# A change to a kernel

A Trainium2 kernel in raw Bass. Each change is traced through the code before it is run; then its result is given, and at the end why.

## The inputs

From the reference program:

~~~python
kernel_name = 'mk_xattn_ffn_d4_seqx_r8_9ecff3'
~~~

The reference program's inputs, by name, type and shape:

~~~text
x: float32 [16, 64, 128]
ctx_1024: float32 [16, 64, 128]
fside_1x16xSxS2_0: float32 [1, 16, 64, 64]
mask_BxS2_if0: int32 [16, 64]
mask_Bx1xSxS2_ik1: int32 [16, 1, 64, 64]
L0_xattn_Wq: float32 [128, 128]
L0_xattn_bq: float32 [128]
L0_xattn_Wk: float32 [128, 128]
L0_xattn_bk: float32 [128]
L0_xattn_Wv: float32 [128, 128]
L0_xattn_bv: float32 [128]
L0_xattn_Wo: float32 [128, 128]
L0_xattn_bo: float32 [128]
L0_ffn_gate_w: float32 [128, 8]
L0_ffn_gate_b: float32 [8]
L0_ffn_rw1: float32 [8, 128, 256]
L0_ffn_rb1: float32 [8, 256]
L0_ffn_rw2: float32 [8, 128, 256]
L0_ffn_rb2: float32 [8, 256]
L0_ffn_rw3: float32 [8, 256, 128]
L0_ffn_rb3: float32 [8, 128]
L0_ffn_sw1: float32 [2, 128, 256]
L0_ffn_sb1: float32 [2, 256]
L0_ffn_sw2: float32 [2, 128, 256]
L0_ffn_sb2: float32 [2, 256]
L0_ffn_sw3: float32 [2, 256, 128]
L0_ffn_sb3: float32 [2, 128]
L1_xattn_wqg: float32 [128]
L1_xattn_bqg: float32 [128]
L1_xattn_wkg: float32 [128]
L1_xattn_bkg: float32 [128]
L1_xattn_wvg: float32 [128]
L1_xattn_bvg: float32 [128]
L1_xattn_wql: float32 [128]
L1_xattn_bql: float32 [128]
L1_xattn_wkl: float32 [128]
L1_xattn_bkl: float32 [128]
L1_xattn_wvl: float32 [128]
L1_xattn_bvl: float32 [128]
L1_xattn_wp: float32 [128]
L1_xattn_bp: float32 [128]
L1_ffn_weight_q: int8 [128, 128]
L1_ffn_weight_scale: float32 [128]
L1_ffn_bias: float32 [128]
L2_xattn_Wk: float32 [128, 128]
L2_xattn_bk: float32 [128]
L2_xattn_Wv: float32 [128, 128]
L2_xattn_bv: float32 [128]
L2_xattn_Wq: float32 [128, 128]
L2_xattn_bq: float32 [128]
L2_xattn_Woff: float32 [80, 128]
L2_xattn_boff: float32 [80]
L2_xattn_Wo: float32 [128, 128]
L2_xattn_bo: float32 [128]
L2_ffn_scores: float32 [512, 8]
L2_ffn_expert_weights: float32 [512, 2]
L2_ffn_expert_indices: int32 [512, 2]
L2_ffn_w1: float32 [8, 128, 512]
L2_ffn_w2: float32 [8, 512, 128]
L2_ffn_bias: float32 [128]
L3_xattn_W_q: float32 [128, 128]
L3_xattn_b_q: float32 [128]
L3_xattn_W_k: float32 [128, 128]
L3_xattn_b_k: float32 [128]
L3_xattn_W_v: float32 [128, 128]
L3_xattn_b_v: float32 [128]
L3_xattn_W_o: float32 [128, 128]
L3_xattn_b_o: float32 [128]
L3_ffn_w_gate: float32 [384, 128]
L3_ffn_w_up: float32 [384, 128]
L3_ffn_w_down: float32 [128, 384]
~~~

## The kernel

This version passes the check below. Parts that the changes do not touch are left out, as marked.

~~~python
from contextlib import ExitStack
import numpy as np
import concourse.bass as bass
from concourse import mybir
P = 128
B, S, D = 16, 64, 128
T = B * S
NT = T // P
H, HD = 16, 8
NK = 5
NE, NSH, TOPK, FH = 8, 2, 2, 256
T2 = 512
# ... lines 13 to 27 left out
NC_EXP = len(COLS)
# ... lines 29 to 31 left out
NQ = NE + NSH
ACT_BLOCKS = (1, 4, 7)
C_ID = 0
# ... lines 35 to 60 left out
        for h2 in range(2):
# ... lines 62 to 75 left out
def over(ap, axis, n):
    wide = ap.unsqueeze(axis)
    shape = list(wide.shape)
    shape[axis] = n
    return wide.broadcast_to(shape)
def build(nc, A, out):
    ctx = ExitStack()
    with ctx:
        def sb(name, shape, dt=F32):
            return ctx.enter_context(nc.sbuf_tensor(name, shape, dt))
        def sem(name):
            return ctx.enter_context(nc.semaphore(name))
        V, G, PE, AC = nc.vector, nc.gpsimd, nc.tensor, nc.scalar
# ... lines 89 to 93 left out
        x_tm = sb("x_tm", [P, NT, D])
        h_tm = sb("h_tm", [P, NT, D])
        h_fm = sb("h_fm", [P, T])
        ctx_fm = sb("ctx_fm", [P, T])
# ... lines 98 to 105 left out
        ps = ctx.enter_context(nc.psum_tensor("ps", [P, 8, 512], F32))
        def row(name):
            return rows[:, ROWS.index(name), :]
        def col(name):
            i = COLS.index(name)
            return cols[:, i:i + 1]
        def mat(name):
            return mats[:, MATS.index(name), :]
        ident = const[:, C_ID:C_ID + P]
        dve_chain, pool_chain = sem("dve_chain"), sem("pool_chain")
        chained = {"dve": 0, "pool": 0}
        def dve_link(ins):
            chained["dve"] += 1
            ins.then_inc(dve_chain, 1)
            V.wait_ge(dve_chain, chained["dve"])
# ... lines 121 to 124 left out
        def pool_link(ins):
            chained["pool"] += 1
            ins.then_inc(pool_chain, 1)
            G.wait_ge(pool_chain, chained["pool"])
        x_in, const_in, ctxf_in, rest_in = [sem("x_in0"), sem("x_in1")], sem("const_in"), sem("ctxf_in"), sem("rest_in")
        cols_in, rows0_in = sem("cols_in"), sem("rows0_in")
        REST = 16 * 11
        moe0_in = sem("moe0_in")
        x_done = sem("x_done")
# ... lines 134 to 140 left out
        block = ctx.enter_context(nc.Block())
        first_mats = 4
        mats0_in = sem("mats0_in")
# ... lines 144 to 164 left out
        def _(act):
            act.dma_start(mats[:, 0:first_mats], A["mats"][:, 0:first_mats]).then_inc(mats0_in, 16)
            act.dma_start(ctx_fm[:], A["ctx_fm"]).then_inc(ctxf_in, 16)
        cleared = sem("cleared")
        TABLE_SET, V4_CLEAR, KV_CLEAR, V4_CLEAR_AGAIN = 1, 2, 3, 4
        table = sb("table", [P, 2])
        @block.gpsimd
        def _(pool):
            G.memset(table[:], 1.0).then_inc(cleared, 1)
            G.memset(v4[:], 0.0).then_inc(cleared, 1)
# ... lines 175 to 177 left out
        n_sub, n_fm = [0], [0]
        stat_ready, std_ready, tr_ready = sem("var"), sem("std"), sem("hT")
        shift_ready, h_first, h_rest = sem("shift"), sem("h_first"), sem("h_rest")
        shift = sb("shift", [P, NT])
        ON_DVE = 5
        def tile_stats(j):
            return V.bn_stats(stats[:, j, :], x_tm[:, j, :])
        def layernorm(feature_major=True, between=None):
# ... lines 186 to 245 left out
        class HalfNorm:
# ... lines 247 to 252 left out
            def moments(self, dve):
                for j in self.tiles:
                    ins = V.bn_aggr(mv[:, j, :], stats[:, j, :])
                dve_link(ins)
                V.tensor_scalar(rstd[:, self.cols], mv[:, self.cols, 1], EPS, None, ALU.add).then_inc(half_var, 1)
            def root(self, act):
                AC.activation(table[:, 1:2], table[:, 0:1], ACT.Sqrt)
                act.wait_ge(half_var, self.m + 1)
                AC.activation(rstd[:, self.cols], rstd[:, self.cols], ACT.Sqrt).then_inc(half_std, 1)
            def factors(self, dve):
                dve.wait_ge(half_std, self.m + 1)
                dve_link(V.reciprocal(rstd[:, self.cols], rstd[:, self.cols]))
                V.scalar_tensor_tensor(out=shift[:, self.cols], in0=mv[:, self.cols, 0], scalar=-1.0,
                                       in1=rstd[:, self.cols], op0=ALU.mult, op1=ALU.mult).then_inc(half_shift, 1)
# ... lines 267 to 272 left out
            def apply_on_dve(self, dve, tiles):
                for i in tiles:
                    j = 4 * self.k + i
                    V.tensor_scalar(h_tm[:, j, :], x_tm[:, j, :], mv[:, j, 0:1], rstd[:, j:j + 1],
                                    ALU.subtract, ALU.mult).then_inc(half_h, 1)
            def wait(self, eng):
                eng.wait_ge(half_h, 4 * self.m + 4)
            def turn(self, pe, bank):
                self.wait(pe)
                for i in range(4):
                    ins = PE.transpose(ps[:, bank, P * i:P * i + P], h_tm[:, 4 * self.k + i, :], ident)
                ins.then_inc(half_hT, 1)
            def keep_turned(self, act, bank):
                act.wait_ge(half_hT, self.m + 1)
                AC.activation(h_fm[:, 512 * self.k:512 * self.k + 512], ps[:, bank, :], ACT.Copy).then_inc(half_hfm, 1)
            def wait_turned(self, eng):
                eng.wait_ge(half_hfm, self.m + 1)
        def all_stats(tiles=range(NT)):
            for j in tiles:
                ins = tile_stats(j)
            dve_link(ins)
        def wait_h_tm(eng):
            eng.wait_ge(h_first, n_sub[0])
            eng.wait_ge(h_rest, 2 * n_sub[0])
        def wait_h_fm(eng, half=1):
            eng.wait_ge(hf_ready, 2 * n_fm[0] - 1 + half)
        k_fm = sb("k_fm", [P, T])
        q_fm = sb("q_fm", [P, T])
        o_fm = sb("o_fm", [P, T])
        SCALE = 1.0 / float(np.sqrt(np.float32(HD)))
        kx = kexp[:].rearrange("p (b h k) -> p b h k", b=B, h=4)
        vx = v4[:].rearrange("p (b c m) -> p b c m", b=B, c=8)
        l2buf = sb("l2buf", [P, 8192])
        bqs = sb("bqs", [P, 2])
        wp_twice = sb("wp_twice", [P, 1])
        bias = arena[:, 8192:9216]
        masks = arena[:, 9216:9728].bitcast(I32).rearrange("p (j k) -> p j k", j=NT)
# ... lines 310 to 323 stand in the diff
                nonf = nonf.bitcast(I32)
                for at in range(0, width, step):
                    v = t[:, at:at + step]
# ... lines 327 to 331 left out
            def expand_keys(dve):
                dve.wait_ge(k_sb, 2)
                for k in range(2):
                    src = over(k_fm[:, 512 * k:512 * k + 512].rearrange("p (b k) -> p b k", b=8), 2, 4)
                    hm = over(over(const[:, C_HM:C_HM + 4], 2, S), 1, 8)
                    ins = V.tensor_tensor(kx[:, 8 * k:8 * k + 8], src, hm, ALU.mult)
                ins.then_inc(kx_ready, 1)
# ... lines 339 to 346 stand in the diff
                if half == 1:
                    V.sem_inc(v_sb, 1)
            def guard_keys(dve):
# ... lines 350 to 357 stand in the diff
                    c0 = (par * 2 + h2) * HD
                    for g in range(4):
                        src = vdup[r, g].rearrange("p b (c h d) -> p b c h d", c=4, h=4)[:, :, :, par * 2 + h2, :]
# ... lines 361 to 404 stand in the diff
                      beside_dve=nothing):
            if masked:
                kx_ready, vx_ready, bq_ok, guard = prepared
            else:
                kx_ready, vx_ready, bq_ok, v_sb = prepared
            s = lambda name: sem(f"{layer}_{name}")
# ... lines 411 to 910 left out
        def _(sp):
            for i, name in enumerate(("w_gate", "w_up")):
                sp.dma_start(wn[:, 3 * i:3 * i + 3, :], A[name].rearrange("(c p) i -> p c i", p=P)).then_inc(rest_in, 16)
            sp.dma_start(wn[:, 6:9, :], A["w_down"].rearrange("p (c i) -> p c i", c=3)).then_inc(rest_in, 16)
# ... lines 915 to 925 left out
        def _(pool):
            pool.wait_ge(scales_ok, 1)
            pool_link(G.tensor_tensor(blocks, blocks, over(winv[:], 2, 32), ALU.mult))
            pool_link(G.tensor_scalar(blocks, blocks, MAGIC, -MAGIC, ALU.add, ALU.add))
            G.tensor_tensor(blocks, blocks, over(wsc[:], 2, 32), ALU.mult).then_inc(wq_ok, 1)
        mask_sb = sb("mask_sb", [P, NT, S], I32)
# ... lines 932 to 940 left out
        def _(sp):
            sp.dma_start(wq8[:], A["wq8"]).then_inc(rest_in, 16)
            sp.dma_start(l2buf[:, 0:26 * P], A["picks"]).then_inc(rest_in, 16)
            for b in range(2):
                sp.dma_start(mask_sb[S * b:S * b + S],
                             A["mask"].rearrange("(j b) s -> b j s", b=2)[b].partition_broadcast(S)).then_inc(rest_in, 16)
# ... lines 947 to 1087 left out
            def _(pool):
                for i in range(2):
                    pool.wait_ge(dve_chain, max_marks[i])
                    G.tensor_tensor(at[:, i], at[:, i], over(m32[:, i], 2, 32), ALU.subtract).then_inc(sub_ok, 1)
# ... lines 1092 to 1104 left out
        l3_keys = (sem("L3_k_ps"), sem("L3_k_sb"))
        def int8_linear(n):
# ... lines 1107 to 1175 left out
            def _(act):
                keys_values_l2_blocks(act, (2, 3), 0)
                act.wait_ge(xT_ps, 1)
                AC.activation(xT, ps[:, 4, :].bitcast(BF16), ACT.Copy).then_inc(xT_ok, 1)
# ... lines 1180 to 1184 left out
        def deformable(n):
            s = lambda name: sem(f"def_{name}")
            q_ps, q_sb, qt_ps, qt_ok, qx_ok = s("q_ps"), s("q_sb"), s("qt_ps"), s("qt"), s("qx")
            off_ps, parts_ok, parts1_ok, mv_ps, ix_ok = s("off_ps"), s("parts0"), s("parts1"), s("moved_ps"), s("ix")
            bc_ps, half_ok, ramp_ok, near_ok = s("bc_ps"), s("half"), s("ramp"), s("near")
            smp_ps, smp_ok, turned = s("sampled_ps"), s("sampled"), s("turned")
            cx_ok = s("ctx_sb")
            v_ok, prod_ok, sc_ok, e_ok, p_ok, c_ok, cT_ps, cT_ok, y_ps = (
                s("sv"), s("prod"), s("scores"), s("exp"), s("weights"), s("ctx"), s("ctxT_ps"), s("ctxT"), s("y"))
            off_sb, edge_ps, edge_ok = s("off_sb"), s("edge_ps"), s("edge")
            kvc = kexp[:].rearrange("p (j h m) -> p j h m", j=NT, h=H)
# ... lines 1196 to 1220 stand in the diff
                return c in ACT_BLOCKS
            def on_act(m):
                return len(ACT_BLOCKS) * (m // 10) + sum(c <= m % 10 for c in ACT_BLOCKS)
# ... lines 1224 to 1227 left out
            def _(pe):
# ... lines 1229 to 1238 left out
                pe.wait_ge(l3_keys[1], 2)
                for j in range(NT):
                    for b in range(2):
                        c = (j // 2) * 256 + P * b
# ... lines 1243 to 1277 stand in the diff
                AC.activation(warm, const[:, C_BIAS1:C_BIAS1 + 1], ACT.Exp)
                for k in range(2):
                    act.wait_ge(q_ps, k + 1)
                    AC.activation(q_fm[:, 512 * k:512 * k + 512], ps[:, 6 + k, :], ACT.Identity,
                                  bias=col("L2_xattn_bq")).then_inc(q_sb, 1)
                for g in range(2):
                    act.wait_ge(off_ps, g + 1)
                    AC.activation(off[g], ps[:, 2 + g, :], ACT.Identity,
                                  bias=cols[:, NC_EXP + 4 * NQ + g:NC_EXP + 4 * NQ + g + 1]).then_inc(off_sb, 1)
                    if g == 0:
                        for k in range(2):
                            act.wait_ge(l3_keys[0], k + 1)
                            AC.activation(k_fm[:, 512 * k:512 * k + 512], ps[:, k, :], ACT.Identity,
                                          bias=col("L3_xattn_b_k")).then_inc(l3_keys[1], 1)
            def positions(eng, E, link, g, pairs, done):
# ... lines 1293 to 1296 left out
                eng.wait_ge(off_sb, g + 1)
                eng.wait_ge(scales_ok, 2)
# ... lines 1299 to 1314 left out
                link(E.tensor_copy(parts[g][:, 0, c], o))
                link(E.tensor_tensor(t, o, parts[g][:, 0, c], ALU.subtract))
                E.tensor_scalar(o, o, S - 0.5, S + 0.5, ALU.max, ALU.min)
# ... lines 1318 to 1342 stand in the diff
                dve.wait_ge(qt_ps, 1)
                for c in range(4):
                    src = ps[:, c // 2, 256 * (c % 2):256 * (c % 2) + 256].rearrange("p (b h d) -> p h b d", b=2, h=H)
# ... lines 1346 to 1351 stand in the diff
                    hg, half = units[u]
                    m = 10 * u + c
# ... lines 1354 to 1362 left out
                def sample(w):
# ... lines 1364 to 1367 left out
                    if w >= 1:
                        pe.wait_ge(smp_ok, w)
# ... lines 1370 to 1376 left out
                def turn(w):
                    pe.wait_ge(smp_ok, w + 1)
                    if w >= 1:
                        pe.wait_ge(prod_ok, w)
                        pe.wait_ge(v_ok, w)
# ... lines 1382 to 1388 left out
                pe.wait_ge(ix_ok, 1)
# ... lines 1390 to 1392 left out
                for w in range(NW + 2):
                    if w in MOVE_STEPS[1:]:
                        move(pe, MOVE_STEPS.index(w))
                    if w in EDGE_STEPS:
# ... lines 1397 to 1404 stand in the diff
                        turn(w - 2)
                    for c in chunks(w)[3:]:
# ... lines 1407 to 1435 stand in the diff
                    if u >= 2:
                        act.wait_ge(smp_ps, 2 * (u - 1))
                    AC.activation(hat_rows(u, c), ps[:, m % 3, :], ACT.Relu).then_inc(half_ok, 1)
                def other_side(u, c):
                    m = 10 * u + c
                    act.wait_ge(half_ok, on_act(m))
                    AC.activation(hat_rows(u, c), hat_rows(u, c), ACT.Relu, bias=one, scale=-1.0).then_inc(ramp_ok, 1)
                def exponentials(hg):
                    act.wait_ge(sc_ok, hg + 1)
                    AC.activation(sc[:, hg % 2], sc[:, hg % 2], ACT.Exp).then_inc(e_ok, 1)
                def to_sbuf(w):
                    act.wait_ge(smp_ps, w + 1)
                    if w >= 2:
                        act.wait_ge(turned, w - 1)
# ... lines 1450 to 1461 stand in the diff
                for c in ACT_BLOCKS:
                    other_side(0, c)
                for w in range(NW + 2):
# ... lines 1465 to 1479 left out
                    if w % 4 == 2 and w // 4 + 1 < 4:
# ... lines 1481 to 1499 stand in the diff
                    m = 10 * u + c
                    dve.wait_ge(bc_ps, m + 1)
                    if u >= 2:
                        dve.wait_ge(smp_ps, 2 * (u - 1))
                    V.tensor_scalar(hat_rows(u, c), ps[:, m % 3, :], 0.0, 1.0, ALU.max, ALU.min).then_inc(near_ok, 1)
                def hat(u, c):
# ... lines 1506 to 1542 stand in the diff
                for w in range(NW + 2):
                    for c in chunks(w)[:2]:
# ... lines 1545 to 1553 left out
                    if w == 1:
                        wait_h_tm(dve)
                        dve_link(V.tensor_tensor(x_tm[:], x_tm[:], over(row("L2_xattn_bo"), 1, NT), ALU.add))
                    if w % 4 == 1 and w >= 5:
# ... lines 1558 to 1575 stand in the diff
        m2w1 = weights[:, 0:4096].rearrange("p (e f) -> p e f", e=NE)
# ... lines 1577 to 1593 stand in the diff
                    eq = over(idf[:, :, k], 2, NE)
                    ins = V.tensor_tensor(g2[:, :, k, :], eq, over(const[:, C_IOTA:C_IOTA + NE], 1, 4), ALU.is_equal)
                dve_link(ins)
                for k in range(TOPK):
# ... lines 1598 to 1607 stand in the diff
                        dve.wait_ge(y_added, e)
                    for j in range(4):
                        ins = V.scalar_tensor_tensor(out=x_tm[:, j], in0=ps[:, 4 + e % 2, P * j:P * j + P],
# ... lines 1611 to 1615 left out
                for j in range(4):
                    ins = tile_stats(j)
                dve_link(ins)
# ... lines 1619 to 1638 stand in the diff
                                            m2w2[:, e, k, :], start=(k == 0), stop=(k == 3))
                    ins.then_inc(y_ps, 1)
                up(0)
                for e in range(NE):
# ... lines 1643 to 1648 stand in the diff
                    if e >= 2:
                        act.wait_ge(y_ps, e - 1)
# ... lines 1651 to 1655 left out
        def _(sp):
            sp.wait_ge(x_done, 4)
            sp.dma_start(m2w1, A["moe2_w1"]).then_inc(moe2_in, 16)
            sp.dma_start(m2w2, A["moe2_w2"]).then_inc(moe2_in, 16)
            sp.dma_start(idx[:], A["moe2_idx"]).then_inc(moe2_in, 16)
# ... lines 1661 to 1694 stand in the diff
                V.tensor_scalar(tmp, bias, 0.0, 1e4, ALU.max, ALU.min)
# ... lines 1696 to 1700 left out
            if e in (4, 5, 6):
                if e == 6:
                    dve.wait_ge(l3[1], 4)
# ... lines 1704 to 1713 stand in the diff
            s = lambda name: sem(f"ffn3_{name}")
            col_ok, all_ps, scale_ok = s("max_cols"), s("max_all"), s("scale")
            x_ok, mm_ps, gm_ok, g_ok, sig_ok, st_ok, up_ok, gt_ok, o_ok, y_ps = (
                s("x"), s("products"), s("gate_magic"), s("gate"), s("sigmoid"), s("sigmoid_t"), s("up"),
                s("rounded"), s("out"), s("y"))
            banks = (0, 1, 2, 3, 4, 5, 6, 0, 1, 2, 3, 4)
# ... lines 1720 to 1732 left out
            X, GT, UP, GS, OUT = range(5)
# ... lines 1734 to 1736 left out
            def _(pe):
                pe.wait_ge(x_done, n)
                stay_busy(pe, 3, 0)
# ... lines 1740 to 1899 left out
        def _(sp):
            for k in range(2):
                sp.wait_ge(halves_done, k + 1)
                sp.dma_start(out.rearrange("(j p) d -> p j d", p=P)[:, 4 * k:4 * k + 4], x_tm[:, 4 * k:4 * k + 4])\
                    .then_inc(out_done, 16)
            sp.wait_ge(out_done, 32)
# ... lines 1906 to 1957 left out
~~~

## The check

Each version is built for the chip and then run in the instruction-level simulator with its race detector on. The run must end, and the outputs must be finite and agree with the reference within bounds. A version can fail by a data race, a semaphore race, a deadlock, NaN or inf, wrong values, a read of memory that it has not written, or a refusal by the build. The simulator fills memory that was never written with NaN and refuses most reads of bytes that still belong to an earlier tile.

## Change 1, to the kernel above

~~~diff
--- before.py
+++ after.py
@@ -310,14 +310,13 @@
         seen = arena[:, 9728:10240].rearrange("p (j k) -> p j k", j=NT)
         seen_scale = arena[:, 7168:7680].rearrange("p (j k) -> p j k", j=NT)
         seen_bias = l2buf[:].rearrange("p (j h k) -> p j h k", j=NT, h=H)
-        def keys_values(n, layer, wk, wv, bq, bk, bv, masked, work, banks, ready, keys=None):
-            s = lambda name: sem(f"{layer}_{name}")
-            k_ps, k_sb = keys or (s("k_ps"), s("k_sb"))
+        def last_keys_values(work, banks, keys):
+            s = lambda name: sem(f"L3_{name}")
+            k_ps, k_sb = keys
             kx_ready = s("kx")
             v_ps, v_sb, vx_ready, bq_ok = s("v_ps"), s("v_sb"), s("vx"), s("bq")
             vdup = work[:, 0:2048].rearrange("p (i b e) -> p i b e", i=4, b=4)
             scratch = [work[:, 1024 * i:1024 * i + 1024] for i in range(2, 5)]
-            nb = len(banks)
             def guard(t, width, scratch):
                 step = min(width, 1024)
                 tmp, tmp2, nonf = [v[:, 0:step] for v in scratch]
@@ -339,8 +338,8 @@
             def evacuate(dve, g):
                 dve.wait_ge(rest_in, REST)
                 dve.wait_ge(v_ps, g + 1)
-                V.tensor_tensor(vdup[:, g], ps[:, banks[g % nb], :].rearrange("p (b e) -> p b e", b=4),
-                                over(row(bv), 1, 4), ALU.add).then_inc(v_sb, 1)
+                V.tensor_tensor(vdup[:, g], ps[:, banks[g % 2], :].rearrange("p (b e) -> p b e", b=4),
+                                over(row("L3_xattn_b_v"), 1, 4), ALU.add).then_inc(v_sb, 1)
             def guard_values(dve, half):
                 dve.wait_ge(v_sb, 4)
                 guard(vdup[:, 2 * half:2 * half + 2].rearrange("p i b e -> p (i b e)"), 1024, scratch)
@@ -350,8 +349,8 @@
                 dve.wait_ge(k_sb, 2)
                 guard(k_fm[:], T, scratch)
             def spread_values(act, parts=range(4)):
-                act.wait_ge(v_sb, 5 if masked else 4)
-                act.wait_ge(cleared, V4_CLEAR_AGAIN if masked else V4_CLEAR)
+                act.wait_ge(v_sb, 5)
+                act.wait_ge(cleared, V4_CLEAR_AGAIN)
                 for part in parts:
                     h2, par = part // 2, part % 2
                     r = slice(64 * h2, 64 * h2 + 64)
@@ -361,44 +360,21 @@
                         dst = vx[r, 4 * g:4 * g + 4].rearrange("p b (c t) m -> p b c t m", t=2)[:, :, :, par, c0:c0 + HD]
                         ins = AC.activation(dst, src, ACT.Copy)
                     ins.then_inc(vx_ready, 1)
-            @block.tensor
-            def _(pe):
-                ready(pe)
-                if layer == "L0":
-                    pe.wait_ge(ctxf_in, 16)
-                    pe.wait_ge(mats0_in, 16)
-                else:
-                    pe.wait_ge(rest_in, REST)
-                for k in range(0 if keys else 2):
-                    PE.matmul(ps[:, 6 + k, :], mat(wk), ctx_fm[:, 512 * k:512 * k + 512],
-                              start=True, stop=True).then_inc(k_ps, 1)
-                if not keys:
-                    pe.wait_ge(k_sb, 2)
-                for g in range(4):
-                    if g >= nb:
-                        pe.wait_ge(v_sb, g - nb + 1)
-                    for b in range(4):
-                        for h2 in range(2):
-                            ins = PE.matmul(ps[64 * h2:64 * h2 + 64, banks[g % nb], 128 * b:128 * b + 128],
-                                            ctx_fm[:, (4 * g + b) * S:(4 * g + b + 1) * S], mat(wv),
-                                            start=True, stop=True)
-                    ins.then_inc(v_ps, 1)
-            @block.scalar
-            def _(act):
-                ready(act)
-                act.wait_ge(cols_in, 16)
-                for k in range(0 if keys else 2):
-                    act.wait_ge(k_ps, k + 1)
-                    AC.activation(k_fm[:, 512 * k:512 * k + 512], ps[:, 6 + k, :], ACT.Identity,
-                                  bias=col(bk)).then_inc(k_sb, 1)
+            def values(pe, g):
+                if g == 1:
+                    pe.wait_ge(x_done, 5)
+                if g >= 2:
+                    pe.wait_ge(v_sb, g - 1)
+                for b in range(4):
+                    for h2 in range(2):
+                        ins = PE.matmul(ps[64 * h2:64 * h2 + 64, banks[g % 2], 128 * b:128 * b + 128],
+                                        ctx_fm[:, (4 * g + b) * S:(4 * g + b + 1) * S], mat("L3_xattn_W_v"),
+                                        start=True, stop=True)
+                ins.then_inc(v_ps, 1)
             @block.vector
             def _(dve):
-                ready(dve)
-                dve.wait_ge(const_in, 16)
-                dve.wait_ge(cols_in, 16)
-                V.tensor_scalar(bqs[:, int(masked):int(masked) + 1], col(bq), 1.0 if masked else SCALE, None,
-                                ALU.mult).then_inc(bq_ok, 1)
-            return (kx_ready, vx_ready, bq_ok, guard), (evacuate, guard_keys, expand_keys, guard_values, spread_values, v_sb)
+                V.tensor_scalar(bqs[:, 1:2], col("L3_xattn_b_q"), 1.0, None, ALU.mult).then_inc(bq_ok, 1)
+            return (kx_ready, vx_ready, bq_ok, guard), (values, evacuate, guard_keys, expand_keys, guard_values, spread_values)
         def nothing(eng, t):
             pass
         def attention(n, layer, wq, wo, bo, prepared, masked, bm_ready=None, beside_pe=nothing, beside_act=nothing,
@@ -1196,25 +1172,26 @@
             hats = arena[:].rearrange("p (i r c) -> p i r c", i=2, r=20)
             qt = v4[:, 64:1088].rearrange("p (i h b d) -> p i h b d", i=4, h=H, b=2)
             cxn = v4[:, 1088:2112].rearrange("p (i g c) -> p i g c", i=4, g=4)
-            cx = l2buf[:, 2560:3584].rearrange("p (i b c) -> p i b c", i=4, b=2)
+            late_cx = l2buf[:, 2560:3072].rearrange("p (i b c) -> p i b c", i=2, b=2)
             smp = l2buf[:, 2560:3840].rearrange("p (i k c) -> p i k c", i=2, k=NK)
             prod = v4[:, 2112:2752].rearrange("p (i r c) -> p i r c", i=2, c=16)
             sc = v4[:, 2752:2752 + 320].rearrange("p (i r b) -> p i r b", i=2, b=2)
             mx = v4[:, 3072:3104]
             rs = v4[:, 3104:3136]
             warm = v4[:, 0:1]
-            edge = h_tm[:].rearrange("p j d -> p (j d)")[:, 0:640].rearrange("p (g i c) -> p g i c", g=4, i=4)
+            edge = mask_sb[:].rearrange("p j k -> p (j k)")[:, 0:480].bitcast(F32).rearrange("p (g i c) -> p g i c", g=3, i=4)
             spread_rows = const[:, C_SPREAD:C_SPREAD + 16 * NK]
             spare = ctx_tm[:].rearrange("p j d -> p (j d)")
-            off = [l2buf[:, 5632:6144], spare[:, 0:512]]
-            t1 = [l2buf[:, 6144:6656], spare[:, 512:1024]]
+            off = [o_fm[:, 512:1024], spare[:, 0:512]]
+            t1 = [o_fm[:, 0:512], spare[:, 512:1024]]
             parts = [v.bitcast(BF16).rearrange("p (i c) -> p i c", i=3) for v in (l2buf[:, 3840:4608], v4[:, 3136:3904])]
             ixm = l2buf[:, 4608:5632].bitcast(BF16).rearrange("p (g c) -> p g c", g=4)
             qx = l2buf[:, 0:2560].rearrange("p (i r c) -> p i r c", i=2, c=16)
             sv = l2buf[:, 5632:8192].rearrange("p (i r c) -> p i r c", i=2, c=16)
             turned_ps = ps[:, 6:8, :].rearrange("p k c -> p (k c)")[:, 0:NK * P]
             turned_rows = turned_ps.rearrange("p (r c) -> p r c", c=32)
-            units = [(hg, half) for hg in range(4) for half in range(2)]
+            units = [(hg, half) for half in range(2) for hg in range(4)]
+            early_cx = spare[:, 512:1024].rearrange("p (i b c) -> p i b c", i=2, b=2)
             one = const[:, C_IOTA + 1:C_IOTA + 2]
             qscale = 1.0 / float(np.sqrt(HD))
             def is_act(c):
@@ -1243,35 +1220,43 @@
                         ins = PE.matmul(ps[S * (j % 2):S * (j % 2) + S, c // 512, c % 512:c % 512 + P],
                                         h_fm[:, P * j + S * b:P * j + S * b + S], mat("L2_xattn_Wq"), start=True, stop=True)
                 ins.then_inc(qt_ps, 1)
-            MOVES = ((0, slice(0, 256)), (0, slice(256, 512)), (1, slice(0, 512)), (2, slice(0, 512)), (3, slice(0, 512)))
-            MOVE_STEPS = (None, 0, 1, 5, 7)
-            def move(pe, k):
-                hg, c = MOVES[k]
-                if k == 3:
-                    pe.wait_ge(edge_ok, 1)
-                if k >= 1:
-                    pe.wait_ge(ix_ok, k)
-                    pe.wait_ge(parts1_ok, 1 if hg < 2 else 2)
+            MOVE_STEPS = (None, 0, 1, 3, 5, 7, 9, 11)
+            def moved(u):
+                hg, half = units[u]
+                return hg, slice(256 * half, 256 * half + 256)
+            def move(pe, u):
+                hg, c = moved(u)
+                edges = sum(step < MOVE_STEPS[u] for step in EDGE_STEPS) if u else 0
+                if edges:
+                    pe.wait_ge(edge_ok, edges)
+                if u >= 1:
+                    pe.wait_ge(ix_ok, u)
+                if u >= 2:
+                    pe.wait_ge(parts1_ok, (1, 2, 3)[max(u // 2 - 1, 0)])
                 for i in range(3):
                     ins = PE.matmul(ps[:, 3, c], picks_b[:, 20 + 3 * (hg % 2) + i, :], parts[hg // 2][:, i, c],
                                     start=(i == 0), stop=(i == 2))
                 ins.then_inc(mv_ps, 1)
-            EDGE_STEPS = (1, 9)
+            EDGE_STEPS = (2, 4, 8, 12)
             def turn_edge(pe, g):
-                pe.wait_ge(ix_ok, (3, 5)[g])
-                pe.wait_ge(parts1_ok, g + 1)
-                for i in range(4):
-                    ins = PE.matmul(ps[:, 3, 80 * i:80 * i + 80], off[g][:, P * i:P * i + P], spread_rows,
+                pe.wait_ge(ix_ok, 1 + sum(step < EDGE_STEPS[g] for step in MOVE_STEPS[1:]))
+                if g >= 1:
+                    pe.wait_ge(parts1_ok, g)
+                for i in range(2):
+                    j = 2 * (g // 2) + i
+                    ins = PE.matmul(ps[:, 3, 80 * i:80 * i + 80], off[g % 2][:, P * j:P * j + P], spread_rows,
                                     start=True, stop=True)
                 ins.then_inc(edge_ps, 1)
             def keep_edge(act, g):
                 act.wait_ge(edge_ps, g + 1)
-                AC.activation(edge[:, 2 * g:2 * g + 2].rearrange("p g i c -> p i g c"),
-                              ps[:, 3, 0:320].rearrange("p (i g c) -> p i g c", i=4, g=2), ACT.Identity,
+                if g >= 3:
+                    act.wait_ge(p_ok, g - 2)
+                AC.activation(edge[:, g % 3].rearrange("p (h i) c -> p i h c", h=2),
+                              ps[:, 3, 0:160].rearrange("p (i h c) -> p i h c", i=2, h=2), ACT.Identity,
                               bias=const[:, C_LAST:C_LAST + 1], scale=-0.5).then_inc(edge_ok, 1)
-            def keep_positions(act, k):
-                hg, c = MOVES[k]
-                act.wait_ge(mv_ps, k + 1)
+            def keep_positions(act, u):
+                hg, c = moved(u)
+                act.wait_ge(mv_ps, u + 1)
                 AC.activation(ixm[:, hg, c], ps[:, 3, c], ACT.Identity, bias=const[:, C_BIAS1:C_BIAS1 + 1]).then_inc(ix_ok, 1)
             @block.scalar
             def _(act):
@@ -1318,25 +1303,33 @@
                 link(E.tensor_copy(parts[g][:, 1, c], t))
                 E.tensor_tensor(parts[g][:, 2, c], t, parts[g][:, 1, c], ALU.subtract).then_inc(done, 1)
             NW = 2 * len(units)
+            moe2_bias = []
             def chunks(w):
                 return list(range(5 * (w % 2), 5 * (w % 2) + 5)) if w // 2 + 1 < len(units) else []
             def hat_rows(u, c):
                 return hats[:, u % 2, 2 * c:2 * c + 2, :].rearrange("p r c -> p (r c)")
-            def weigh(eng, E, link, hg):
-                eng.wait_ge(p_ok, hg + 1)
-                eng.wait_ge(v_ok, 4 * hg + 4)
-                values = sv[:, hg % 2].rearrange("p r (b d) -> p (r b) d", b=2)
-                link(E.tensor_tensor(values, values, over(sc[:, hg % 2].rearrange("p r b -> p (r b)"), 2, HD), ALU.mult))
-                by_k = sv[:, hg % 2].rearrange("p (i k h) c -> p i k (h c)", i=4, k=NK)
+            def weigh(eng, E, link, g):
+                eng.wait_ge(p_ok, g + 1)
+                eng.wait_ge(v_ok, 4 * g + 4)
+                values = sv[:, g % 2].rearrange("p r (b d) -> p (r b) d", b=2)
+                link(E.tensor_tensor(values, values, over(sc[:, g % 2].rearrange("p r b -> p (r b)"), 2, HD), ALU.mult))
+                by_k = sv[:, g % 2].rearrange("p (i k h) c -> p i k (h c)", i=4, k=NK)
                 link(E.tensor_tensor(by_k[:, :, 0:2], by_k[:, :, 0:2], by_k[:, :, 2:4], ALU.add))
                 link(E.tensor_tensor(by_k[:, :, 0], by_k[:, :, 0], by_k[:, :, 1], ALU.add))
-                E.tensor_tensor(cxn[:, :, hg], by_k[:, :, 0], by_k[:, :, 4], ALU.add).then_inc(c_ok, 1)
+                E.tensor_tensor(cxn[:, 2 * (g // 2):2 * (g // 2) + 2, 2 * (g % 2):2 * (g % 2) + 2].rearrange("p i h c -> p h i c"),
+                                by_k[:, :, 0].rearrange("p (h i) c -> p h i c", h=2),
+                                by_k[:, :, 4].rearrange("p (h i) c -> p h i c", h=2), ALU.add).then_inc(c_ok, 1)
             @block.gpsimd
             def _(pool):
+                positions(pool, G, pool_link, 1, slice(0, 4), parts1_ok)
                 positions(pool, G, pool_link, 0, slice(4, 8), parts1_ok)
-                positions(pool, G, pool_link, 1, slice(0, 8), parts1_ok)
-                for hg in range(3):
-                    weigh(pool, G, pool_link, hg)
+                positions(pool, G, pool_link, 1, slice(4, 8), parts1_ok)
+                weigh(pool, G, pool_link, 0)
+                pool.wait_ge(p_ok, 1)
+                pool_link(G.tensor_tensor(x_tm[:, 4:NT], x_tm[:, 4:NT], over(row("L2_ffn_bias"), 1, 4), ALU.add))
+                moe2_bias.append(chained["pool"])
+                for g in range(1, 3):
+                    weigh(pool, G, pool_link, g)
             @block.vector
             def _(dve):
                 positions(dve, V, dve_link, 0, slice(0, 4), parts_ok)
@@ -1346,6 +1339,37 @@
                     bias = over(row("L2_xattn_bq").rearrange("p (h d) -> p h d", h=H), 2, 2)
                     ins = V.tensor_tensor(qt[:, c], src, bias, ALU.add)
                 ins.then_inc(qt_ok, 1)
+            def turn_context(pe, half, cx, bank):
+                pe.wait_ge(cx_ok, half + 1)
+                for i in range(2):
+                    for b in range(2):
+                        ins = PE.transpose(ps[:, bank, 256 * i + P * b:256 * i + P * b + P], cx[:, i, b, :], ident)
+                ins.then_inc(cT_ps, 1)
+            def project_context(pe, half, bank):
+                pe.wait_ge(cT_ok, half + 1)
+                for i in range(4):
+                    j = 4 * half + i
+                    ins = PE.matmul(ps[:, bank, P * i:P * i + P], o_fm[:, P * j:P * j + P], mat("L2_xattn_Wo"),
+                                    start=True, stop=True)
+                ins.then_inc(y_ps, 1)
+            def keep_context(act, half, cx):
+                act.wait_ge(c_ok, 2 * half + 2)
+                for b in range(2):
+                    src = cxn[:, 2 * half:2 * half + 2].rearrange("p i g (h b d) -> p i (g h) b d", h=4, b=2)[:, :, :, b, :]
+                    ins = AC.activation(cx[:, :, b, :].rearrange("p i (h d) -> p i h d", h=H), src, ACT.Copy)
+                ins.then_inc(cx_ok, 1)
+            def keep_turned_context(act, half, bank):
+                act.wait_ge(cT_ps, half + 1)
+                dst = o_fm[:, 512 * half:512 * half + 512].rearrange("p (i t b q) -> p i t b q", i=2, t=2, b=2)
+                src = ps[:, bank, :].rearrange("p (i b t q) -> p i t b q", i=2, b=2, t=2)
+                for i in range(2):
+                    ins = AC.activation(dst[:, i], src[:, i], ACT.Copy)
+                ins.then_inc(cT_ok, 1)
+            def add_context(dve, half, bank):
+                t = slice(4 * half, 4 * half + 4)
+                dve.wait_ge(y_ps, half + 1)
+                dve_link(V.tensor_tensor(x_tm[:, t], x_tm[:, t], ps[:, bank, :].rearrange("p (j d) -> p j d", j=4), ALU.add))
+                all_stats(range(4 * half, 4 * half + 4))
             @block.tensor
             def _(pe):
                 def broadcast(u, c):
@@ -1397,8 +1421,8 @@
                         turn_edge(pe, EDGE_STEPS.index(w))
                     if w == 0:
                         sample(0)
-                    if w in (0, 2, 6, 10):
-                        pe.wait_ge(ix_ok, {0: 2, 2: 3, 6: 4, 10: 5}[w])
+                    if w % 2 == 0 and chunks(w):
+                        pe.wait_ge(ix_ok, w // 2 + 2)
                     for c in chunks(w)[:3]:
                         broadcast(w // 2 + 1, c)
                     if w >= 2:
@@ -1407,29 +1431,24 @@
                         broadcast(w // 2 + 1, c)
                     if 0 < w < NW:
                         sample(w)
-                pe.wait_ge(cx_ok, 1)
-                for jp in range(4):
-                    for b in range(2):
-                        ins = PE.transpose(ps[:, jp // 2, 256 * (jp % 2) + P * b:256 * (jp % 2) + P * b + P],
-                                           cx[:, jp, b, :], ident)
-                    if jp % 2 == 1:
-                        ins.then_inc(cT_ps, 1)
-                for k in range(2):
-                    pe.wait_ge(cT_ok, k + 1)
-                    for i in range(4):
-                        j = 4 * k + i
-                        ins = PE.matmul(ps[:, 2 + k, P * i:P * i + P], o_fm[:, P * j:P * j + P], mat("L2_xattn_Wo"),
-                                        start=True, stop=True)
-                    ins.then_inc(y_ps, 1)
+                    if w == 14:
+                        pe.wait_ge(edge_ok, 4)
+                        turn_context(pe, 0, early_cx, 3)
+                    if w == 15:
+                        project_context(pe, 0, 3)
+                late_norm.turn(pe, 3)
             @block.scalar
             def _(act):
-                def spread_q(hg):
+                def spread_q(g):
                     act.wait_ge(qt_ok, 1)
-                    if hg >= 2:
-                        act.wait_ge(prod_ok, 4 * (hg - 1))
-                    src = over(qt[:, :, 4 * hg:4 * hg + 4].rearrange("p i h b d -> p i (h b d)"), 2, NK)
-                    dst = qx[:, hg % 2].rearrange("p (i k h) c -> p i k (h c)", i=4, k=NK)
-                    AC.activation(dst, src, ACT.Copy, scale=qscale).then_inc(qx_ok, 1)
+                    if g >= 2:
+                        act.wait_ge(prod_ok, 4 * (g - 1))
+                    dst = qx[:, g % 2].rearrange("p (g i k h) c -> p g i k (h c)", g=2, i=2, k=NK)
+                    for h2 in range(2):
+                        hg = 2 * (g % 2) + h2
+                        src = over(qt[:, 2 * (g // 2):2 * (g // 2) + 2, 4 * hg:4 * hg + 4].rearrange("p i h b d -> p i (h b d)"), 2, NK)
+                        ins = AC.activation(dst[:, h2], src, ACT.Copy, scale=qscale)
+                    ins.then_inc(qx_ok, 1)
                 def ramp(u, c):
                     m = 10 * u + c
                     act.wait_ge(bc_ps, m + 1)
@@ -1450,12 +1469,12 @@
                     AC.activation(smp[:, w % 2].rearrange("p k (b q) -> p b k q", b=2),
                                   ps[:, 4:6, 0:NK * S].rearrange("p b (k q) -> p b k q", k=NK), ACT.Copy).then_inc(smp_ok, 1)
                 def keep_values(w):
-                    hg, jp = w // 4, w % 4
+                    g, r = w // 4, w % 4
                     act.wait_ge(turned, w + 1)
                     act.wait_ge(prod_ok, w + 1)
-                    if jp == 0 and hg >= 2:
-                        act.wait_ge(c_ok, hg - 1)
-                    AC.activation(sv[:, hg % 2, 20 * jp:20 * jp + 20], turned_rows[:, :, 16:32], ACT.Copy).then_inc(v_ok, 1)
+                    if r == 0 and g >= 2:
+                        act.wait_ge(c_ok, g - 1)
+                    AC.activation(sv[:, g % 2, 20 * r:20 * r + 20], turned_rows[:, :, 16:32], ACT.Copy).then_inc(v_ok, 1)
                 keep_positions(act, 0)
                 for c in ACT_BLOCKS:
                     ramp(0, c)
@@ -1481,19 +1500,15 @@
                         spread_q(w // 4 + 1)
                     if w % 4 == 2 and w >= 6:
                         exponentials(w // 4 - 1)
+                    if w == 13:
+                        keep_context(act, 0, early_cx)
+                    if w == 15:
+                        keep_turned_context(act, 0, 3)
+                    if w == 16:
+                        late_norm.root(act)
                 exponentials(3)
-                act.wait_ge(c_ok, 4)
-                for b in range(2):
-                    src = cxn[:].rearrange("p i g (h b d) -> p i (g h) b d", h=4, b=2)[:, :, :, b, :]
-                    ins = AC.activation(cx[:, :, b, :].rearrange("p i (h d) -> p i h d", h=H), src, ACT.Copy)
-                ins.then_inc(cx_ok, 1)
-                for k in range(2):
-                    act.wait_ge(cT_ps, k + 1)
-                    dst = o_fm[:, 512 * k:512 * k + 512].rearrange("p (i t b q) -> p i t b q", i=2, t=2, b=2)
-                    src = ps[:, k, :].rearrange("p (i b t q) -> p i t b q", i=2, b=2, t=2)
-                    for i in range(2):
-                        ins = AC.activation(dst[:, i], src[:, i], ACT.Copy)
-                    ins.then_inc(cT_ok, 1)
+                late_norm.apply_on_act(act, (2, 3))
+                late_norm.keep_turned(act, 3)
             @block.vector
             def _(dve):
                 def near(u, c):
@@ -1506,37 +1521,37 @@
                     if not is_act(c):
                         near(u, c)
                 def multiply(w):
-                    hg, jp = w // 4, w % 4
+                    g, r = w // 4, w % 4
                     dve.wait_ge(turned, w + 1)
-                    if jp == 0:
-                        dve.wait_ge(qx_ok, hg + 1)
-                    V.tensor_tensor(prod[:, w % 2], turned_rows[:, :, 0:16], qx[:, hg % 2, 20 * jp:20 * jp + 20],
+                    if r == 0:
+                        dve.wait_ge(qx_ok, g + 1)
+                    V.tensor_tensor(prod[:, w % 2], turned_rows[:, :, 0:16], qx[:, g % 2, 20 * r:20 * r + 20],
                                     ALU.mult).then_inc(prod_ok, 1)
                 def add_up(w):
-                    hg, jp, pr = w // 4, w % 4, prod[:, w % 2]
+                    g, r, pr = w // 4, w % 4, prod[:, w % 2]
                     dve.wait_ge(prod_ok, w + 1)
-                    if jp == 0 and hg >= 2:
-                        dve.wait_ge(c_ok, hg - 1)
-                    dve_link(V.tensor_reduce(sc[:, hg % 2, 20 * jp:20 * jp + 20, :],
+                    if r == 0 and g >= 2:
+                        dve.wait_ge(c_ok, g - 1)
+                    dve_link(V.tensor_reduce(sc[:, g % 2, 20 * r:20 * r + 20, :],
                                              pr.rearrange("p r (b d) -> p r b d", b=2), AX.X, ALU.add))
-                def by_point(hg):
-                    v = sc[:, hg % 2].rearrange("p (i k h) b -> p i (h b) k", i=4, k=NK)
+                def by_point(g):
+                    v = sc[:, g % 2].rearrange("p (i k h) b -> p i (h b) k", i=4, k=NK)
                     return v, lambda t: t.rearrange("p (i c) -> p i c", i=4)
-                def keep_inside(hg):
-                    v = sc[:, hg % 2].rearrange("p r b -> p (r b)")
-                    dve_link(V.tensor_tensor(v, v, edge[:, hg].rearrange("p i c -> p (i c)"), ALU.mult))
-                def softmax(hg):
-                    v, ic = by_point(hg)
-                    dve.wait_ge(edge_ok, hg // 2 + 1)
-                    keep_inside(hg)
+                def keep_inside(g):
+                    v = sc[:, g % 2].rearrange("p r b -> p (r b)")
+                    dve_link(V.tensor_tensor(v, v, edge[:, g % 3].rearrange("p i c -> p (i c)"), ALU.mult))
+                def softmax(g):
+                    v, ic = by_point(g)
+                    dve.wait_ge(edge_ok, g + 1)
+                    keep_inside(g)
                     dve_link(V.tensor_reduce(ic(mx), v, AX.X, ALU.max))
                     V.tensor_tensor(v, v, over(ic(mx), 3, NK), ALU.subtract).then_inc(sc_ok, 1)
-                def normalise(hg):
-                    v, ic = by_point(hg)
-                    dve.wait_ge(e_ok, hg + 1)
+                def normalise(g):
+                    v, ic = by_point(g)
+                    dve.wait_ge(e_ok, g + 1)
                     dve_link(V.tensor_reduce(ic(rs), v, AX.X, ALU.add))
                     V.reciprocal(rs, rs)
-                    keep_inside(hg)
+                    keep_inside(g)
                     V.tensor_tensor(v, v, over(ic(rs), 3, NK), ALU.mult).then_inc(p_ok, 1)
                 for c in range(10):
                     hat(0, c)
@@ -1558,18 +1573,35 @@
                         softmax(w // 4 - 1)
                     if w % 4 == 3 and w >= 7:
                         normalise(w // 4 - 1)
+                    if w == 16:
+                        add_context(dve, 0, 3)
+                        late_norm.moments(dve)
+                    if w == 17:
+                        late_norm.factors(dve)
+                        late_norm.apply_on_dve(dve, (0, 1))
                 normalise(3)
                 weigh(dve, V, dve_link, 3)
-                for k in range(2):
-                    dve.wait_ge(y_ps, k + 1)
-                    dve_link(V.tensor_tensor(x_tm[:, 4 * k:4 * k + 4], x_tm[:, 4 * k:4 * k + 4],
-                                             ps[:, 2 + k, :].rearrange("p (j d) -> p j d", j=4), ALU.add))
-                    all_stats(range(4 * k, 4 * k + 4))
+            def late_half_pe(pe, step):
+                if step == 0:
+                    pe.wait_ge(v_ok, NW)
+                    turn_context(pe, 1, late_cx, 6)
+                else:
+                    project_context(pe, 1, 7)
+            def late_half_act(act, step):
+                if step == 0:
+                    keep_context(act, 1, late_cx)
+                else:
+                    keep_turned_context(act, 1, 6)
+            def late_half_dve(dve):
+                dve.wait_ge(pool_chain, moe2_bias[0])
+                add_context(dve, 1, 7)
                 V.sem_inc(x_done, 1)
+            return late_half_pe, late_half_act, late_half_dve, smp_ps, smp_ok, cx_ok
         @block.tensor
         def _(pe):
             pe.wait_ge(picks_ok, 1)
-        deformable(4)
+        late_norm = HalfNorm(0)
+        late_half_pe, late_half_act, late_half_dve, def_smp_ps, def_smp_ok, def_cx_ok = deformable(4)
         moe2_in = sem("moe2_in")
         BIAS_IN = 64 + 48
         bm_ready = sem("bias_seen")
@@ -1577,17 +1609,15 @@
         m2w2 = weights[:, 4096:8192].rearrange("p (e k d) -> p e k d", e=NE, k=4)
         idx = sb("idx", [P, 4, TOPK], I32)
         gw = sb("gw", [P, 4, TOPK])
-        def moe2(n, beside_experts, beside_gelu):
+        def moe2(n, beside_products, beside_experts, beside_gelu):
             s = lambda name: sem(f"moe2_{name}")
             up_ps, g_ok, y_ps, y_added, gates_ok = s("up_ps"), s("gelu"), s("y"), s("y_added"), s("gates")
             hid = arena[:, 0:4096].rearrange("p (i k t) -> p i k t", i=2, k=4)
             idf = arena[:, 4096:4104].rearrange("p (j k) -> p j k", j=4)
             g2 = arena[:, 4128:4192].rearrange("p (j k e) -> p j k e", j=4, k=2)
             gates = arena[:, 4192:4224].rearrange("p (j e) -> p j e", j=4)
-            layernorm()
             @block.vector
             def _(dve):
-                beside_experts(dve, -1)
                 dve.wait_ge(moe2_in, 64)
                 dve_link(V.tensor_copy(idf, idx[:]))
                 for k in range(TOPK):
@@ -1598,10 +1628,8 @@
                     ins = V.tensor_tensor(g2[:, :, k, :], g2[:, :, k, :], over(gw[:, :, k], 2, NE), ALU.mult)
                 dve_link(ins)
                 dve_link(V.tensor_tensor(gates, g2[:, :, 0, :], g2[:, :, 1, :], ALU.add))
-                wait_h_tm(dve)
-                dve_link(V.tensor_tensor(x_tm[:], x_tm[:], over(row("L2_ffn_bias"), 1, NT), ALU.add))
-                for j in range(4, NT):
-                    tile_stats(j)
+                late_norm.wait(dve)
+                dve_link(V.tensor_tensor(x_tm[:, 0:4], x_tm[:, 0:4], over(row("L2_ffn_bias"), 1, 4), ALU.add))
                 for e in range(NE):
                     dve.wait_ge(y_ps, e + 1)
                     if e >= 1:
@@ -1619,20 +1647,20 @@
                 V.sem_inc(x_done, 1)
             @block.tensor
             def _(pe):
-                wait_h_fm(pe)
+                late_norm.wait_turned(pe)
                 pe.wait_ge(moe2_in, 64)
                 def up(e):
                     for k in range(4):
                         if e >= 1:
                             pe.wait_ge(g_ok, 4 * (e - 1) + k + 1)
-                        elif k >= 2:
-                            pe.wait_ge(l3_v_sb, 4 if k == 2 else 3)
                         PE.matmul(ps[:, k, :], m2w1[:, e, P * k:P * k + P], h_fm[:, 0:T2], start=True, stop=True)\
                             .then_inc(up_ps, 1)
                 def down(e):
                     pe.wait_ge(g_ok, 4 * e + 4)
                     if e >= 2:
                         pe.wait_ge(y_added, e - 1)
+                    else:
+                        pe.wait_ge(def_smp_ok, 16)
                     for j in range(4):
                         for k in range(4):
                             ins = PE.matmul(ps[:, 4 + e % 2, P * j:P * j + P], hid[:, e % 2, k, P * j:P * j + P],
@@ -1643,6 +1671,7 @@
                     if e + 1 < NE:
                         up(e + 1)
                     down(e)
+                    beside_products(pe, e)
             @block.scalar
             def _(act):
                 for e in range(NE):
@@ -1661,34 +1690,34 @@
             sp.dma_start(gw[:], A["moe2_gw"]).then_inc(moe2_in, 16)
         @block.gpsimd
         def _(pool):
-            pool.wait_ge(h_first, n_sub[0] + 1)
-            pool.wait_ge(h_rest, 2 * (n_sub[0] + 1))
+            pool.wait_ge(def_cx_ok, 2)
             G.memset(v4[:], 0.0).then_inc(cleared, 1)
         @block.sync
         def _(sp):
-            sp.wait_ge(x_done, 5)
+            sp.wait_ge(def_smp_ps, 16)
             sp.wait_ge(moe2_in, 64)
             sp.dma_start(masks, A["attn_mask"].rearrange("(j p) k -> p j k", p=P)).then_inc(moe2_in, 16)
             for b in range(2):
                 sp.dma_start(bias[S * b:S * b + S].rearrange("p (h k) -> p h k", h=H),
                              A["attn_bias"].rearrange("h q k -> q h k")).then_inc(moe2_in, 16)
-        def free_after_5(eng):
-            eng.wait_ge(x_done, 5)
-        l3, (evacuate, guard_keys, expand_keys, guard_values, spread_values, l3_v_sb) = keys_values(
-            6, "L3", "L3_xattn_W_k", "L3_xattn_W_v", "L3_xattn_b_q", "L3_xattn_b_k", "L3_xattn_b_v",
-            True, l2buf[:, 0:5120], (6, 7, 3, 2), free_after_5, keys=l3_keys)
+        l3, (values, evacuate, guard_keys, expand_keys, guard_values, spread_values) = last_keys_values(
+            l2buf[:, 0:5120], (6, 7), l3_keys)
         seen_order = (7, 6, 5, 4, 3, 2, 1, 0)
         most = arena[:, 7680:8192].rearrange("p (j k) -> p j k", j=NT)
         def beside_experts(dve, e):
-            if e < 0:
-                for g in range(4):
-                    evacuate(dve, g)
-            elif e == 0:
+            if e == 0:
+                late_half_dve(dve)
                 guard_keys(dve)
             elif e == 1:
+                evacuate(dve, 0)
+                evacuate(dve, 1)
                 expand_keys(dve)
-            elif e in (2, 3):
-                guard_values(dve, e - 2)
+            elif e == 2:
+                evacuate(dve, 2)
+                evacuate(dve, 3)
+                guard_values(dve, 0)
+            elif e == 3:
+                guard_values(dve, 1)
             if e == 3:
                 tmp = arena[:, 6144:7168]
                 dve.wait_ge(moe2_in, BIAS_IN)
@@ -1704,10 +1733,21 @@
                 for j in seen_order[3 * (e - 4):3 * (e - 3)]:
                     V.tensor_tensor(seen_bias[:, j], bias.rearrange("p (h k) -> p h k", h=H),
                                     over(most[:, j], 1, H), ALU.min).then_inc(bm_ready, 1)
+        def beside_products(pe, e):
+            if e < 2:
+                late_half_pe(pe, e)
+            elif e == 2:
+                values(pe, 0)
+                values(pe, 1)
+            elif e == 3:
+                values(pe, 2)
+                values(pe, 3)
         def beside_gelu(act, e):
+            if e < 2:
+                late_half_act(act, e)
             if e >= 5:
                 spread_values(act, {5: (0, 1), 6: (2,), 7: (3,)}[e])
-        moe2(5, beside_experts, beside_gelu)
+        moe2(5, beside_products, beside_experts, beside_gelu)
         layernorm()
         attention(6, "L3", "L3_xattn_W_q", "L3_xattn_W_o", "L3_xattn_b_o", l3, True, bm_ready)
         def ffn3(n):
~~~

### Trace

1. Hunks in order.
   - `keys_values` becomes `last_keys_values`. Its PE/ACT blocks go, `values(pe, g)` uses banks 6 and 7, and bqs column 1 stays.
   - `late_cx`, `edge` (now in mask_sb), `off[0]`/`t1[0]` (now in o_fm), `units` order and `early_cx` change.
   - Moves become eight and edges four, both in bank 3.
   - `weigh` regroups, and Pool gains an x_tm[4:8] bias add.
   - Context helpers are split by half. Half 0 runs inside the loop in bank 3; `late_norm` begins inside the loop and is turned in bank 3 after it; half 1 runs in moe2 with banks 6 and 7.
   - moe2 drops its layernorm and changes waits. The v4 clear and mask DMA get new waits. `beside_products` is added.

2. Do the moves and edges overwrite bank 3 early? `MOVE_STEPS` is 0,1,3,5,7,9,11 for u=1..7. Edges are at 2,4,8,12.
   - Edge 0 waits ix_ok 1+2=3 (moves 0..2), edge 1 waits 4, edge 2 waits 6, edge 3 waits 8. These equal the moves issued so far.
   - Move 3 waits edge_ok 1, moves 4 and 5 wait 2, moves 6 and 7 wait 3, and each also waits ix_ok u.
   - Every write follows ACT's read of the previous contents.

3. Are parts and off ready? Pool's order is (g1, first half), (g0, second half), (g1, second half), giving parts1_ok 1,2,3.
   - u=2,3 use parts[1] first half and wait 1. u=4,5 use parts[0] second half and wait 2. u=6,7 wait 3.
   - Edge g=1 reads off[1] first half with wait 1; g=2 reads off[0] second half with 2; g=3 with 3. Matches.
   - Broadcasts of unit w//2+1 wait ix_ok w//2+2. At w=12 that is 8, and move 7 was issued at w=11.

4. Shapes. mask_sb has 512 words; 480 = 3·4·40. Edge group g is 160 wide, equal to sc's 80·2. Slot 0 is rewritten at g=3 after `p_ok` 1, which follows `keep_inside(0)` both times. The edge copy, `spread_q` and `weigh` all treat the four rows as (h i): w=4g+r gives unit 2g+r//2, hence hg=2(g%2)+r//2, half=g//2. Consistent. `sample` and the last mask_sb reader are in left-out lines, so nothing is concluded from them.

5. Do the new homes alias live data? off[0] (o_fm 512:1024) is last read at edge 2; ACT rewrites it in moe2 e=1, after PE's cT_ps 2. t1[0] (o_fm 0:512) is finished by parts1_ok 2, which PE waits for before move 4, long before w=15. early_cx is spare 512:1024 = t1[1], finished by parts1_ok 3. It reaches ACT through mv_ps before w=13. off[1] is spare 0:512, disjoint. late_cx overlaps smp slot 0, but c_ok 4 needs v_ok 16, so turn(14) is over.

6. Does w=13..17 deadlock?
   - ACT at w=13 waits c_ok 2. Pool's weigh(1) needs p_ok 2 (DVE w=11, after ACT's exponentials at w=10) and v_ok 8. DVE's own c_ok comes only after v_ok 16, which ACT has not reached, so 2 means groups 0 and 1.
   - PE at w=14 waits edge_ok 4 and cx_ok 1. ACT at w=15 waits cT_ps 1. PE at w=15 projects after cT_ok 1, and bank 3 has been read. DVE at w=16 waits y_ps 1, then moments. ACT at w=16 waits half_var, and DVE at w=17 waits half_std.
   - `softmax(3)` at w=17 precedes factors. ACT's `exponentials(3)` needs only that, then `apply_on_act` and PE's turn. `late_norm`'s four half_h increments come from tiles 0,1 (DVE) and 2,3 (ACT). The chain is acyclic.

7. Is x_tm[4:8] safe between Pool and DVE? DVE adds `L2_xattn_bo` with a link at w=1. Pool waits p_ok 1, which is later, and pool_links. DVE's second half waits `pool_chain` at moe2_bias[0]. The half-0 add touches tiles 0..3 only. Each token gets the ffn bias once: Pool for 4..7, moe2 for 0..3 after `late_norm.wait`. Stats for 4..7 are taken after both adds.

8. moe2 banks.
   - `up(0)` uses banks 0..3. Bank 3 is released by wait_turned. Banks 0..2 are released because the hats read from them fed samples 14 and 15.
   - `down(0)` and `down(1)` use 4 and 5 after smp_ok 16.
   - Bank 6 waits v_ok 16, and each v_ok follows prod_ok, so DVE's reads have ended too. Bank 7 follows on the same grounds.
   - `values(0)` in bank 6 follows cT_ok 2. `values(1)` in bank 7 waits x_done 5. `values(2)` and `values(3)` wait v_sb 1 and 2.

9. Cross waits in moe2. DVE at e=0 waits deformable y_ps 2, given by PE after down(1), which does not wait for y_added. DVE at e=1 waits v_ps 1,2, given after down(2), whose wait is y_added 1, already met. DVE at e=2 waits v_ps 3,4, after down(3) with y_added 2, met. ACT at e=0 waits c_ok 4, and at e=1 cT_ps 2 after down(0). Either placement of `beside_gelu` beside the gelus works. v_sb reaches 5 at e=3, before ACT's e=5. No cycle.

10. Does reuse of l2buf, arena and v4 race? Guard scratch covers l2buf 2048:5120, including late_cx, the first half of ixm and parts[0]; DVE has already seen y_ps 2, after PE's reads. vdup over qx is written by DVE, the reader of qx. seen_bias reaches rows 1,0 only after vx_ready 4. idf and gates in arena follow v_ok 16. The masks/bias DMA into 8192:9728 waits smp_ps 16, so sample(15) has read its hats. The v4 memset waits cx_ok 2, which implies c_ok 4, all weighing, spreading and moves.

11. Removed waits. The old PE block waited rest_in for mats. PE now comes past `picks_ok`, and earlier deformable matmuls read mats. The picks come by a `rest_in` DMA; the producer of picks_ok is left out. DVE's `bqs` write lost cols_in and const_in, both start-up loads used long before. x_done still reaches 5 then 6. The v4 clear still makes `cleared` 4. HalfNorm's constructor is left out.

12. Operands: Pool touches only SBUF (x_tm, rows, cxn), which is legal. Transposes and projections fill exactly 512 fp32 of one bank, within the one-bank limit of the Trainium skill on PSUM, and groups start and end singly.

13. The riskiest new access is half 1's context in banks 6/7 and late_cx beside the previous users. It is closed by `pe.wait_ge(v_ok, NW)`, `c_ok` 4 and `x_done` 5. No printed line leads to a failure; the remaining doubt is in unprinted lines. The forecast is a pass.

Verdict before the run: it passes the check (chance of passing: 80 in 100).

### Result

The version passed the check.

## Why change 1 passed

A near version failed with a data race:

~~~text
RaceCondition: Single-core race (core 0)
WRITE(l2buf) without proper synchronization with prior op WRITE(l2buf) which is Pool instruction #57, but this WRITE is only synchronized with Pool instructions through #44.
Prior Instruction I-2460 :  PL TensorScalarPtr wait:S[pool_chain]>=32 out=[dt.float32@l2buf_set+5888:[[8192, 128], [1, 256]]] in=[dt.float32@l2buf_set+5888:[[8192, 128], [1, 256]], 63.5, 64.5] op0=AluOpType.max reverse0=False op1=AluOpType.min reverse1=False apply_transpose=False is_tensor_scalar_addr=False is_scalar_tensor_tensor=False is_tensor_tensor_scan=False negate_second_output=False 
[cut]
~~~

From that version to this one:

~~~diff
--- before.py
+++ after.py
@@ -1183,6 +1183,6 @@
             spread_rows = const[:, C_SPREAD:C_SPREAD + 16 * NK]
             spare = ctx_tm[:].rearrange("p j d -> p (j d)")
-            off = [l2buf[:, 5632:6144], spare[:, 0:512]]
-            t1 = [l2buf[:, 6144:6656], spare[:, 512:1024]]
+            off = [o_fm[:, 512:1024], spare[:, 0:512]]
+            t1 = [o_fm[:, 0:512], spare[:, 512:1024]]
             parts = [v.bitcast(BF16).rearrange("p (i c) -> p i c", i=3) for v in (l2buf[:, 3840:4608], v4[:, 3136:3904])]
             ixm = l2buf[:, 4608:5632].bitcast(BF16).rearrange("p (g c) -> p g c", g=4)
~~~

The easiest place to break is the new home of `off[0]` and `t1[0]`. `sv = l2buf[:, 5632:8192]` covers the near version's `off[0]` at 5632:6144 and `t1[0]` at 6144:6656. ACT writes `sv[:, 0]` from `keep_values(0)` on.

The change also makes Pool compute `positions` for group 1's first half before group 0's second half. The early moves, u=2 and 3, wait only `parts1_ok` 1, so they cover only that first piece.

The message names a Pool clip to 63.5 and 64.5 at `l2buf_set+5888`, 256 wide. That is 5632+256, the second half of `off[0]`, with Pool known only through #44 and not #57. The later writer is likely ACT's `keep_values(0)`, at 5632:5952; the message cuts the pair. Edge 2 would also read 5888:6144 at w=8, after that overwrite (not run).

`o_fm` removes the overlap. Its first later writer, `keep_turned_context(act, 0, 3)` at w=15, follows move 4's wait for `parts1_ok` 2. Columns 512:1024 are rewritten in moe2 e=1, after edge 2's read.

The old kernel kept `l2buf` safe: Pool did that half first, `move` 1 waited `parts1_ok` 1, and edge 0 read all of `off[0]` before `turn(0)`. The rule, that bytes reused by another engine need an ordering wait, comes from the message and the code.

On a chip. No chip run of this version is shown, and a pass in the simulator leaves that open.

The trace in hindsight. The forecast was right. Step 5 decided it: it placed `off[0]` and `t1[0]` in `o_fm` and followed both to their next writers. Step 3 supplied the `parts1_ok` counts 1, 2, 3. Step 5 did not say what the old home would have met: `sv` over `l2buf` 5632:8192. Step 13 named banks 6/7 and `late_cx` as the riskiest access, while the near run failed on `off[0]`. The pass settles, for the simulator, the doubts left open in step 4 (`sample` and the last `mask_sb` reader) and step 11 (`picks_ok`'s producer and HalfNorm's constructor), all of which rested on left-out lines.

To carry over. When a change reorders which piece an engine computes first and lets its scratch live longer, recheck every overlay on that scratch against the count the next writer has really waited for.
